# A change to a kernel

A Trainium2 kernel in raw Bass. Each change is traced through the code before it is run; then its result is given, and at the end why.

## The inputs

From the reference program:

~~~python
kernel_name = 'mk_gnn_preln_d4_gnn_r8_22ed6f'
~~~

The reference program's inputs, by name, type and shape:

~~~text
x: float32 [6250, 64]
src: int32 [200000]
dst: int32 [200000]
edge_attr_16: float32 [200000, 16]
edge_attr_8: float32 [200000, 8]
edge_weight: float32 [200000]
L0_gnn_W: float32 [3, 64, 64]
L0_gnn_b: float32 [3, 64]
L1_gnn_W1: float32 [64, 80]
L1_gnn_W2: float32 [64, 64]
L1_gnn_att_l: float32 [64]
L1_gnn_att_r: float32 [64]
L1_gnn_bias: float32 [64]
L1_gnn_ln_gamma: float32 [64]
L1_gnn_ln_beta: float32 [64]
L2_gnn_W1: float32 [136, 64]
L2_gnn_b1: float32 [64]
L2_gnn_W2: float32 [64, 64]
L2_gnn_b2: float32 [64]
L3_gnn_W: float32 [64, 64]
L3_gnn_attn_l: float32 [64]
L3_gnn_attn_r: float32 [64]
L3_gnn_bias: float32 [64]
~~~

## The kernel

This version passes the check below. Parts that the changes do not touch are left out, as marked.

~~~python
import math
from contextlib import ExitStack
import numpy as np
import concourse.bass as bass
from concourse import mybir
F32 = mybir.dt.float32
I32 = mybir.dt.int32
BF16 = mybir.dt.bfloat16
ALU = mybir.AluOpType
ACT = mybir.ActivationFunctionType
AX = mybir.AxisListType
P = 128
N_NODES = 6250
N_EDGES = 200000
D = 64
LAYERS = 3
D16, D8 = 16, 8
T = -(-N_NODES // P)
TP = -(-T // 4) * 4
NB = T + 1
KC = -(-N_EDGES // (P * 32)) * 32
SLAB = 16
GE = 2 * P
BODY = 16
LAG = 8
CA = 4
BODY_A = 8
NGR = KC // 2
NCH = NGR // BODY
NG = -(-(-(-N_EDGES // GE) + T - 1) // BODY) * BODY
PLACED = [2, 3, 5, 9, 15, 15]
ACT_BINS = 28
NS = 2 * 1024
SCHED = 7
SCHED_A = 4
PAY = 32
NO_DST = 8192
W_AT, SRC_AT, DST_AT, E16_AT, E8_AT = 0, 1, 2, 3, 19
ROW = D + 1
NGA = KC // CA
NA = -(-(-(-N_EDGES // (CA * P)) + T - 1) // BODY_A) * BODY_A
ITER_A = NA // BODY_A
RING_A = 8
PEELED_A = 9
RING = 4
COLS = RING * 2 * BODY
ITER = NG // BODY
PASSES = 6
PIECE = BODY
AHEAD = 5
ON_CHIP = 4
ON_CHIP_E = 2
RING_E = 7
SLOTS = 8
TILES_A_STEP = 4
STEPS_N = TP // 4
PAD_TILES = TP - T
NO_SCORE = -2.0 ** 60
BIG = 2.0 ** 100
START = 2.0 ** 90
MAX_NORM = 1.0 - 0.004
ATANH_MAX = math.atanh(MAX_NORM)
LN_EPS = 1e-5
assert 7 * KC <= CA * NA + 2 * NG + BODY * 2 * D8 + COLS * ROW and RING_A * 2 * BODY * ROW <= COLS * ROW + 2 * TP * D + TP * ROW
assert STEPS_N % 2 == 1 and KC % (2 * BODY) == 0 and NCH % RING == 1
assert NCH * BODY_A == NGA and (NCH - PEELED_A) % RING_A == 0 and NA - NGA <= RING_A * BODY_A - 2 * BODY_A
assert P * SCHED_A >= NA + BODY_A and NGA < 512 and ITER_A == NCH + 6
assert NG - NGR <= RING * BODY - BODY and NG - NGR >= T - 1
assert max(PLACED) * 2 * SLAB <= 512 and sum(PLACED) * 2 * SLAB == KC and KC % (2 * SLAB) == 0
assert NS * P >= N_EDGES and P * SCHED >= NG + BODY and P * SCHED >= NGR + 2 * BODY
C_ID, C_TRI, C_IOTA, C_ONE, C_BIN, C_GRP = 0, P, 2 * P, 3 * P, 4 * P, 4 * P + NB
C_GRP_A = C_GRP + SCHED
C_PAD = C_GRP_A + SCHED_A
C_MID = C_PAD + PAD_TILES
C_ROW = C_MID + NB
C_ALL = C_ROW + 1
B_GCN, B_BIAS, B_GAMMA, B_BETA, B_B1, B_B2, B_BIAS3 = 0, 3, 4, 5, 6, 7, 8
N_ROWS = 9
N_SMALL = 40
def need(eng, sem, value):
    if isinstance(value, int) and value <= 0:
        return
    eng.wait_ge(sem, value)
class Own:
    def __init__(self, eng, sem):
        self.eng, self.sem, self.n = eng, sem, 0
    def wait(self):
        need(self.eng, self.sem, self.n)
    def count(self, instruction):
        instruction.then_inc(self.sem, 1)
        self.n = self.n + 1
def build(nc, d, out):
    with ExitStack() as ctx:
        def sb(name, shape, dt=F32):
            return ctx.enter_context(nc.sbuf_tensor(name, shape, dt))
        def sem(name):
            return ctx.enter_context(nc.semaphore(name))
        X = sb("X", [P, TP, D])
        MASK_END, SRCI_END = CA * NA, CA * NA + 2 * NG
        G_START = SRCI_END + BODY * 2 * D8
        UZ_START = G_START + COLS * ROW
        Y_START = UZ_START + 2 * TP * D
        area = sb("area", [P, Y_START + TP * ROW])
        UZ = area[:, UZ_START:Y_START].rearrange("p (h t c) -> p h t c", h=2, c=D)
        U, Z = UZ[:, 0, :, :], UZ[:, 1, :, :]
# ... lines 106 to 121 left out
        SRC = sb("SRC", [P, KC + 2 * BODY], I32)
        EAV = sb("EAV", [P, CA * NA])
        DLA = sb("DLA", [P, CA * NA])
        bucket, mask, signs, rank, dst_raw, pos, pos_hi = (area[:, i * KC:(i + 1) * KC] for i in range(7))
# ... lines 126 to 134 left out
        slab = y_flat[:, 0:2 * SLAB * PAY].rearrange("p (h s c) -> p h s c", h=2, c=PAY)
        slab_pos = sb("slab_pos", [P, 2, SLAB], I32)
# ... lines 137 to 187 left out
        OH = sb("OH", [P, 8, 2, P])
        OHB = sb("OHB", [P, 8, 2, P], BF16)
        OH_A = OH[:, :, :, :].rearrange("p q s c -> p (q s c)").rearrange("p (q s c) -> p q s c", q=4, s=CA)
        OHB_A = OHB[:, :, :, :].rearrange("p q s c -> p (q s c)").rearrange("p (q s c) -> p q s c", q=4, s=CA)
        EL = sb("EL", [P, 8, CA])
        pair = sb("pair", [P, 8, 2])
        E8S = sb("E8S", [P, 8, P], BF16)
        small_ring = {n: sb("r_" + n, [P, 8]) for n in ("dm", "corr", "gm", "a1", "a2")}
        V = sb("V", [P, 4, 2, P])
        V_A = V[:, :, :, :].rearrange("p r s c -> p (r s c)").rearrange("p (r s c) -> p r s c", r=2, s=CA)
        RES = sb("RES", [P, LAG + NA + BODY_A])
        RESw = sb("RESw", [P, BODY_A + LAG])
        DLw = sb("DLw", [P, 2 * BODY])
        u_, w_, arg_ = (sb("e_" + n, [P, 8, CA]) for n in ("u", "w", "arg"))
        oh_flat = OH[:, :, :, :].rearrange("p q s c -> p (q s c)")
        H = oh_flat[:, 0:4 * 2 * D].rearrange("p (r s c) -> p r s c", s=2, c=D)
        RB = oh_flat[:, 8 * D:8 * D + 4 * 3 * ROW].bitcast(BF16).rearrange("p (r s k c) -> p r s k c", s=2, k=3, c=ROW)
        ZR = sb("ZR", [P, 4, 2, ROW])
        ZR_A = ZR[:, :, :, :].rearrange("p r s c -> p (r s c)").rearrange("p (r s c) -> p r s c", r=2, s=CA)
        v_flat = V[:, :, :, :].rearrange("p r s c -> p (r s c)")
        gid = v_flat[:, 0:NG]
        E8P = v_flat.bitcast(BF16).rearrange("p (g k c) -> p g k c", k=8, c=2 * D8)
        e8_flat = v_flat.bitcast(BF16).rearrange("p (g c) -> p g c", c=P)
        e8_rest = prod16
        we_f, we_rest = oh_flat[:, 0:P].rearrange("p (h c) -> p h c", h=2), oh_flat[:, P:2 * P]
        we_parts = oh_flat[:, 2 * P:4 * P].bitcast(BF16).rearrange("p (k c) -> p k c", c=P)
        we_low = oh_flat[:, 4 * P:4 * P + 2]
        E8T = sb("E8T", [P, 4, P], BF16)
        chosen = sb("chosen", [P, ON_CHIP])
        code = OHB[:, :, :, :].rearrange("p q s c -> p (q s c)")[:, 0:ON_CHIP * P]
        tile_rows = [t_.bitcast(BF16) if t_ is v_flat else t_ for t_ in
                     (OHT[:, :, :].rearrange("p r e -> p (r e)"), v_flat)]
        parts_e = [Z[:, :, :].rearrange("p t c -> p (t c)").bitcast(BF16)[:, 0:34 * 3 * D].rearrange("p (t k c) -> p t k c", k=3, c=D),
                   W[:, :].bitcast(BF16)[:, 0:(T - 34) * 3 * D].rearrange("p (t k c) -> p t k c", k=3, c=D)]
        chosen_e = chosen[:, 0:ON_CHIP_E]
        zr_flat = ZR[:, :, :, :].rearrange("p r s c -> p (r s c)").bitcast(BF16)
        oh_tail = oh_flat[:, 8 * D + 4 * 3 * ROW:8 * P * 2].bitcast(BF16)
        code_e = oh_tail[:, 0:ON_CHIP_E * P]
        odd_tiles = list(range(1, T, 2))
        even_tiles = list(range(0, T, 2))
        def tile_hot_e(t):
            r = t % RING_E
            if r < 4:
                return zr_flat[:, r * ON_CHIP_E * P:(r + 1) * ON_CHIP_E * P]
            return oh_tail[:, (r - 3) * ON_CHIP_E * P:(r - 2) * ON_CHIP_E * P]
        def table_part_e(t):
            return (parts_e[0][:, t, :, :] if t < 34 else parts_e[1][:, t - 34, :, :]).rearrange("p k c -> p (k c)")
        def tile_hot(t):
            at = t % SLOTS // 2 * (ON_CHIP * P)
            return tile_rows[t % 2][:, at:at + ON_CHIP * P]
        u_parts = U[:, :, :].rearrange("p t c -> p (t c)").bitcast(BF16).rearrange("p (k t c) -> p k t c", k=2, c=D)
        Z3 = [u_parts[:, 0, :, :], u_parts[:, 1, :, :],
              EAV[:, 0:TP * D // 2].bitcast(BF16).rearrange("p (t c) -> p t c", c=D)]
        bank = [ctx.enter_context(nc.psum_tensor(f"bank{i}", [P, 512], F32)) for i in range(8)]
        ps_x = [bank[0], bank[1]]
        ps_m = [bank[2], bank[7]]
        ps_e = [bank[3], bank[4]]
        ps_a = [bank[5], bank[6]]
        ps_tt = [bank[5], bank[0]]
        ps_ty = [bank[6], bank[1]]
        ps_code = bank[4]
        ps_rows = [bank[2], bank[3], bank[7], bank[0]]
        ps_code_e, ps_rows_e = bank[1], bank[0]
        packed = nc.dram_tensor("packed", (P, NS, PAY), F32).ap()
        e8_items = nc.dram_tensor("e8_items", (P, NG * 2 * D8), F32).ap()
        packed_rows = packed.rearrange("p s c -> (p s) c")
        packed_groups = packed.rearrange("p (g s) c -> p g s c", s=2)
        packed_groups_a = packed.rearrange("p (g s) c -> p g s c", s=CA)
        table = nc.dram_tensor("table", (P * TP, ROW), F32).ap()
        sched_d = nc.dram_tensor("sched_d", (2 * P * SCHED,), I32).ap()
        sched_ad = nc.dram_tensor("sched_ad", (P * SCHED_A,), I32).ap()
        s_const, s_w, s_x, s_dst = sem("s_const"), sem("s_w"), sem("s_x"), sem("s_dst")
        first_rows = sem("first_rows")
        s_gid, win_done = sem("s_gid"), sem("win_done")
        cleared, quads_made = sem("cleared"), sem("quads_made")
        e8_out = [sem("e8_out0"), sem("e8_out1")]
        e8_in, src_in, rows_here = sem("e8_in"), sem("src_in"), sem("rows_here")
        dve_done = sem("dve_done")
        counted, prefixes = sem("counted"), sem("prefixes")
        bucket_made, signs_summed = sem("bucket_made"), sem("signs_summed")
        sched_made, sched_stored, sched_loaded = sem("sched_made"), sem("sched_stored"), sem("sched_loaded")
        pos_made = sem("pos_made")
        slab_in = [sem("slab_in0"), sem("slab_in1")]
        scattered = [sem("scattered0"), sem("scattered1")]
        pack_in = [sem("pack_in0"), sem("pack_in1")]
        unpacked = sem("unpacked")
        w_small = sem("w_small")
        fn_arg, fn_res = sem("fn_arg"), sem("fn_res")
        mm_src, tr_ready = sem("mm_src"), sem("tr_ready")
        blocks_made = sem("blocks_made")
        ut_ready, y_ready, y_copied = sem("ut_ready"), sem("y_ready"), sem("y_copied")
        table_made, table_stored = sem("table_made"), sem("table_stored")
        idx_ready = [sem("idx_ready0"), sem("idx_ready1")]
        gathered = [[sem(f"gathered{h}_{q}") for q in range(BODY)] for h in (0, 1, 2)]
        taken_e, squared_e, tile_made_e, tile_ready_e = sem("taken_e"), sem("squared_e"), sem("tile_made_e"), sem("tile_ready_e")
        chosen_ready_e, code_spread_e, code_ready_e = sem("chosen_ready_e"), sem("code_spread_e"), sem("code_ready_e")
        tile_used_e = sem("tile_used_e")
        go = sem("go")
        oh_ready, el_ready, x_ready = sem("oh_ready"), sem("el_ready"), sem("x_ready")
        mt_ready, v_ready, of_edge = sem("mt_ready"), sem("v_ready"), sem("of_edge")
        a_done, b_done, e_done, h_done = sem("a_done"), sem("b_done"), sem("e_done"), sem("h_done")
        rest_done, split_done = sem("rest_done"), sem("split_done")
        dm_done = sem("dm_done")
        shift_ready, arg_ready, p_ready = sem("shift_ready"), sem("arg_ready"), sem("p_ready")
        zr_ready, agg_ready, acc_done = sem("zr_ready"), sem("agg_ready"), sem("acc_done")
        oht_ready, pre_ready, r_ready = sem("oht_ready"), sem("pre_ready"), sem("r_ready")
        out_made, out_stored = sem("out_made"), sem("out_stored")
        chosen_ready, code_spread, code_ready = sem("chosen_ready"), sem("code_spread"), sem("code_ready")
        tile_ready, tile_used = sem("tile_ready"), sem("tile_used")
        taken = [sem(f"taken{k}") for k in range(ON_CHIP // 2)]
        GCN, ATT, MLP = "gcn", "att", "mlp"
        PLAN = [(GCN, 0), (GCN, NG), (GCN, 2 * NG), (ATT, 0), (MLP, 0), (ATT, NA)]
        SLOPES = {3: 0.01, 5: 0.2}
        def n_items(n):
            return NA if PLAN[n][0] == ATT else NG
        ITEMS_BEFORE = [sum(n_items(m) for m in range(n)) for n in range(PASSES)]
        ROWS_BEFORE = [sum(NGA if PLAN[m][0] == ATT else NGR for m in range(n)) for n in range(PASSES + 1)]
        SHARED = {3: 0, 4: NA, 5: NA + NG}
        WINDOWS = {3: 0, 4: 2 * ITER_A + 1, 5: 2 * ITER_A + 1 + ITER}
        def fetched(n):
            return BODY - {GCN: ON_CHIP, MLP: ON_CHIP_E, ATT: 0}[PLAN[n][0]] // 2
        LANDS = [0, 0, 0, 1, 2, 1]
        def landed(n):
            return 32 * NCH * LANDS[:n].count(LANDS[n])
        def steps(eng, body, lag, on_chip=False):
            for u in range(BODY):
                body(u, 0, on_chip)
            if on_chip:
                with nc.Fori(1, NCH, engines=[eng.engine], hint_back_edge=True) as i:
                    body(None, i, True)
            with nc.Fori(NCH if on_chip else 1, ITER, engines=[eng.engine], hint_back_edge=True) as i:
                body(None, i, False)
            for u in range(lag):
                body(u, ITER, False)
        WORD_OF, FIRST_OF = range(2)
        TOP = T * 1024 + 1023
        def steps_a(eng, body, lag):
            for first in range(2):
                for u in range(BODY_A):
                    body(u, first)
            with nc.Fori(2, ITER_A, engines=[eng.engine], hint_back_edge=True) as i:
                body(None, i)
            for u in range(lag):
                body(u, ITER_A)
        class Tiles:
            def __init__(self, words, bits):
                self.words, self.bits = words, bits
            def __getitem__(self, at):
                return self.words[at] >> self.bits
        class Slots:
            def __init__(self, words):
                self.words = words
            def __getitem__(self, at):
                return self.words[at] & 63
        loads = [0]
        def values(eng, what, n, top):
            loads[0] += 1
            regs = [eng.alloc_register(f"v{loads[0]}_{j}") for j in range(n)]
            eng.load(regs, what)
            return [eng.snap(r, donate=True, min_val=0, max_val=top) for r in regs]
        def items_of(eng, row, i, back, top):
            return values(eng, sched[0:1, row, ds(i * BODY + (LAG - back), BODY + back)], BODY + back, top)
        def quads_of(eng, i):
            return values(eng, quads[0:1, ds(i * (BODY // 4), BODY // 4 + 1)], BODY // 4 + 1, NGR - 1)
        def need_rows(eng, n, quad, u, i):
            if u % 4 == 2 or (u == 0 and isinstance(i, int)):
                eng.wait_ge(rows_here, (quad[(u + 2) // 4 if u else 0] & 1023) + (ROWS_BEFORE[n] + 1))
        def ds(start, size):
            return slice(start, start + size) if isinstance(start, int) else bass.ds(start, size)
        block = ctx.enter_context(nc.Block())
        @block.sync
        def _(sp):
            sp.dma_start(const[:, :], d["constants"]).then_inc(s_const, 16)
            sp.dma_start(dst_raw, d["dst"]).then_inc(s_dst, 16)
            small_loads = [
                (rows[:, :, :], d["rows_b"]),
                (W1_1[:, :], d["w1_1"]), (att_l[:, :], d["att_l"]),
                (att3[:, :], d["att3"]),
            ]
            for h in range(2):
                at = slice(h * D, (h + 1) * D)
                small_loads += [
                    (W0T[at, :, :], d["w0t"]), (W0P[at, :, h, 0:D], d["w0t"]),
                    (W1_1s[:, h, :], d["w1_1"][:, 0:D]), (W3T[:, h, :], d["w3t"]),
                    (RW1[at, h, 0:D], d["w1_2t"]), (RW1[at, h, D + 1:D + 2], d["att_r"]),
                    (RW2[at, h, 0:D], d["w2_1"][0:D, :]), (RW2[at, h, D:2 * D], d["w2_1"][D:2 * D, :]),
                    (W2_2[at, h, :], d["w2_2"]), (RW3[at, h, 0:D], d["w3"]),
                ]
                for k in range(h * D8, P, 2 * D8):
                    small_loads.append((we_f[k:k + D8, h, :], d["w2_1"][2 * D:2 * D + D8, :]))
            sp.wait_ge(cleared, 1)
            for to, what in small_loads:
                sp.dma_start(to, what).then_inc(s_w, 16)
            sp.dma_start(gid, d["group_ids"]).then_inc(s_gid, 16)
            sp.dma_start(X[:, 0:T, :], d["x"]).then_inc(s_x, 16)
            sp.wait_ge(sched_made, 2)
            sp.dma_start(sched_d.rearrange("(r p j) -> p r j", p=P, j=SCHED), sched_i[:, :, :]).then_inc(sched_stored, 16)
            sp.wait_ge(sched_stored, 16)
            sp.dma_start(sched[0:1, :, LAG:LAG + P * SCHED],
                         sched_d.rearrange("(a r n) -> a r n", a=1, r=2)).then_inc(sched_loaded, 16)
            sp.dma_start(sched_ad.rearrange("(p j) -> p j", p=P), sched_ai[:, :]).then_inc(sched_stored, 16)
            sp.wait_ge(sched_stored, 32)
            sp.dma_start(sched_a[0:1, LAG:LAG + P * SCHED_A], sched_ad.rearrange("(a n) -> a n", a=1)).then_inc(sched_loaded, 16)
            sp.wait_ge(pos_made, 1)
            for h in range(2):
                sp.dma_start(slab[:, h, :, :], d["payload"][:, h * SLAB:(h + 1) * SLAB, :]).then_inc(slab_in[h], 16)
                sp.dma_start(slab_pos[:, h, :], pos[:, h * SLAB:(h + 1) * SLAB]).then_inc(slab_in[h], 16)
            for j in range(len(PLACED)):
                sp.wait_ge(pos_made, j + 1)
                with sp.Fori(max(sum(PLACED[:j]), 1), sum(PLACED[:j + 1])) as i:
                    for h in range(2):
                        sp.wait_ge(scattered[h], i * (16 * SLAB))
                        at = i * (2 * SLAB) + h * SLAB
                        sp.dma_start(slab[:, h, :, :], d["payload"][:, bass.ds(at, SLAB), :]).then_inc(slab_in[h], 16)
                        sp.dma_start(slab_pos[:, h, :], pos[:, bass.ds(at, SLAB)]).then_inc(slab_in[h], 16)
            for n in range(PASSES):
                sp.wait_ge(table_made, n + 1)
                sp.dma_start(table.rearrange("(p t) c -> p (t c)", p=P),
                             Y[:, :, :].rearrange("p t c -> p (t c)")).then_inc(table_stored, 16)
                def indices(i, h):
                    if n == 0:
                        sp.wait_ge(src_in, i * (16 * BODY) + 16 * BODY)
                    sp.dma_start(idx[:, h, :], SRC[:, ds(i * (2 * BODY) + BODY * h, BODY)]).then_inc(idx_ready[h], 16)
                def rows_of(i, last):
                    for h in range(2):
                        end = min(BODY // 2 * (h + 1), fetched(n))
                        for q in range(BODY // 2 * h, end):
                            sp.wait_ge(gathered[LANDS[n]][q], i * 32 + (landed(n) + 32))
                            if PLAN[n][0] != ATT or q % 2 == 1:
                                sp.sem_inc(rows_here, 1)
                        if not last:
                            indices(i + 1, h)
                    for q in range(fetched(n), BODY):
                        if PLAN[n][0] == GCN:
                            sp.wait_ge(taken[q - fetched(n)], i + (n * NCH + 1))
                        else:
                            sp.wait_ge(taken_e, i + 1)
                        sp.sem_inc(rows_here, 1)
                for h in range(2):
                    indices(0, h)
                with sp.Fori(0, NCH - 1) as i:
                    rows_of(i, False)
                rows_of(NCH - 1, True)
            sp.wait_ge(out_made, 1)
            full = N_NODES // P
            sp.dma_start(out[0:full * P, :].rearrange("(t p) c -> p t c", p=P), X[:, 0:full, :]).then_inc(out_stored, 16)
            sp.dma_start(out[full * P:N_NODES, :], X[0:N_NODES - full * P, full, :]).then_inc(out_stored, 16)
            sp.wait_ge(out_stored, 32)
        @block.gpsimd
        def _(pool):
            with pool.Fori(0, KC // (2 * SLAB)) as i:
                for h in range(2):
# ... lines 440 to 445 stand in the diff
            for n, (kind, kb) in enumerate(PLAN):
                used, before_n, each, late = {GCN: (agg_ready, ITEMS_BEFORE[n], 1, 0), ATT: (zr_ready, kb, 1, 0),
                                              MLP: (h_done, kb, 3, 2)}[kind]
                pool.wait_ge(table_stored, 16 * (n + 1))
                def gathers(i, slot):
                    for h in range(2):
                        pool.wait_ge(idx_ready[h], i * 16 + 16 * (n * NCH + 1))
                        for q in range(BODY // 2 * h, min(BODY // 2 * (h + 1), fetched(n))):
                            if kind != ATT:
# ... lines 455 to 460 stand in the diff
                                pool.indirect_dma_start(
                                    out=(GA if kind == ATT else G)[:, slot * 2 * BODY + 2 * q + c, :], out_offset=None, in_=table,
                                    in_offset=bass.IndirectOffsetOnAxis(ap=idx[:, h, j:j + 1], axis=0),
                                ).then_inc(gathered[LANDS[n]][q], 16)
                if kind == ATT:
                    for c in range(PEELED_A):
                        gathers(c, c % RING_A)
                    with pool.Fori(0, (NCH - PEELED_A) // RING_A) as i:
                        for k in range(RING_A):
                            gathers(i * RING_A + (PEELED_A + k), (PEELED_A + k) % RING_A)
                    continue
                gathers(0, 0)
                with pool.Fori(0, NCH // RING) as i:
                    for k in range(RING):
                        gathers(i * RING + (k + 1), (k + 1) % RING)
        @block.vector
        def _(v):
            own = Own(v, dve_done)
            asked = [0]
            mm_asked = [0]
            def ask(instruction):
                instruction.then_inc(fn_arg, 1)
                asked[0] += 1
                v.wait_ge(fn_res, asked[0])
            def nodes(tile):
                return tile[:, :]
            def wide(tile):
                return tile[:, :].unsqueeze(2).to_broadcast([P, TP, D])
            def row_of(r):
                return rows[:, r, :].unsqueeze(1).to_broadcast([P, TP, D])
            A, R = small["arg"], small["res"]
            def reduce64(to, what):
                own.wait()
                own.count(v.tensor_reduce(to, what, AX.X, ALU.add))
            def tt(to, a, b, op):
                own.wait()
                own.count(v.tensor_tensor(to, a, b, op))
            def ts(to, a, s1, s2, op0, op1=ALU.bypass):
                own.wait()
                own.count(v.tensor_scalar(to, a, s1, s2, op0, op1))
            def stt(to, a, s, b, op0, op1):
                own.wait()
                own.count(v.scalar_tensor_tensor(to, a, s, b, op0, op1))
            def recip(to, a):
                own.wait()
                own.count(v.reciprocal(to, a))
            def move(to, a):
                return v.tensor_scalar(to, a, 1.0, None, ALU.mult)
            for w in (W0P[:, :, :, :], RW1[:, :, :], RW2[:, :, :], W2_2[:, :, :], RW3[:, :, :]):
                own.count(v.memset(w, 0.0))
            own.wait()
            v.memset(we_f, 0.0).then_inc(cleared, 1)
            v.wait_ge(s_const, 16)
            own.count(v.memset(X[:, T:TP, :], 0.0))
            own.count(v.memset(sched[:, :, :], 0))
            own.count(v.memset(sched_a[:, :], 0))
            own.count(v.memset(rank, 0.0))
            own.count(v.tensor_copy(iota_b[:, :], iota))
            own.count(v.tensor_copy(ident_b[:, :], ident))
            v.wait_ge(s_dst, 16)
            own.count(v.tensor_scalar(pos_hi, dst_raw, 7, None, ALU.logical_shift_right))
            own.wait()
            v.tensor_scalar(bucket, pos_hi, float(T), None, ALU.min).then_inc(bucket_made, 1)
            v.wait_ge(bucket_made, 1)
            low = NB - ACT_BINS
            at0 = own.n
            with v.Fori(0, low) as b:
                own.n = b + at0
                own.wait()
                own.count(v.tensor_scalar(mask, bucket, bins[:, bass.ds(b, 1)], 0.0, ALU.is_equal, ALU.add,
                                          accum_out=cnt[:, bass.ds(b, 1)]))
            own.n = at0 + low
            v.wait_ge(signs_summed, ACT_BINS + 1)
            tt(cnt[:, low:NB], sums[:, low:NB], sums[:, low - 1:NB - 1], ALU.subtract)
            ts(cnt[:, low:NB], cnt[:, low:NB], 0.5, None, ALU.mult)
            own.wait()
            v.tensor_copy(tot[:, :], cnt[:, :]).then_inc(counted, 1)
            v.wait_ge(prefixes, 1)
            own.count(move(tot[:, :], ps_x[0][:, NB:2 * NB]))
            own.wait()
# ... lines 541 to 562 left out
            def item_words(ks, cum_of, bits, top, to):
                n_j = ks.shape[-1]
                by_tile = [P, n_j, T]
                before = before_flat[:, 0:n_j * T].rearrange("p (j t) -> p j t", t=T)
                f0, f1 = sched_f[:, 0, 0:n_j], sched_f[:, 1, 0:n_j]
                tt(before, cum_of[:, 0:T].unsqueeze(1).to_broadcast(by_tile), ks.unsqueeze(2).to_broadcast(by_tile), ALU.is_le)
                reduce64(f0, before)
                tt(before, before, extra[:, 0:T].unsqueeze(1).to_broadcast(by_tile), ALU.mult)
                reduce64(f1, before)
# ... lines 572 to 580 left out
            before = before_flat[:, 0:SCHED * T].rearrange("p (j t) -> p j t", t=T)
            tt(before, floors[:, 0:T].unsqueeze(1).to_broadcast(by_tile), groups.unsqueeze(2).to_broadcast(by_tile), ALU.is_lt)
            tt(before, before, extra[:, 0:T].unsqueeze(1).to_broadcast(by_tile), ALU.mult)
            reduce64(sched_f[:, 0, :], before)
# ... lines 585 to 589 left out
            for units in PLACED:
                c0, c1 = c1, c1 + units * 2 * SLAB
# ... lines 592 to 594 left out
                with v.Fori(0, NB) as b:
# ... lines 596 to 621 left out
            with v.Fori(0, T) as b:
# ... lines 623 to 716 left out
            def run_pass(n):
                kind, kb = PLAN[n]
# ... lines 719 to 735 left out
                def choose(i):
                    need(v, code_spread, i + n * (NCH + 1))
                    at = i * (2 * BODY) + (2 * BODY - ON_CHIP)
                    if n == 0:
                        v.wait_ge(src_in, i * (16 * BODY) + 16 * BODY)
                    move(chosen[:, :], SRC[:, ds(at, ON_CHIP)]).then_inc(chosen_ready, 1)
# ... lines 742 to 748 left out
                def take_rows(i):
                    v.wait_ge(tile_used, i * T + (n * NCH * T + T))
                    need(v, agg_ready, i * BODY + gb)
                    for k in range(ON_CHIP // 2):
                        q = BODY - ON_CHIP // 2 + k
# ... lines 754 to 797 left out
                def add_up(g, r, t):
# ... lines 799 to 801 left out
                    if kind == GCN:
# ... lines 803 to 806 left out
                lag = {GCN: 1, MLP: 7}[kind]
                def step(u, i, t, cols, quad, on_chip):
# ... lines 809 to 813 left out
                    if kind == MLP:
# ... lines 815 to 861 left out
                def windows(i):
                    if kind == GCN:
# ... lines 864 to 866 left out
                    if not last:
                        if kind == MLP:
# ... lines 869 to 871 left out
                def body(u, i, on_chip):
                    for u in range(BODY) if u is None else [u]:
                        if u == 0:
# ... lines 875 to 877 left out
                            if kind != MLP:
# ... lines 879 to 881 left out
                if kind == GCN:
                    choose(0)
                if kind == MLP:
                    choose_e(0)
                clear_sums()
                if n > 0:
# ... lines 888 to 896 left out
                    for lo, hi, on_chip in ((1, NCH, True), (NCH, ITER, False)):
                        with nc.Fori(lo, hi, engines=[v.engine], hint_back_edge=True) as i:
# ... lines 899 to 913 left out
                with v.Fori(1, ITER - AHEAD) as i:
# ... lines 915 to 918 left out
                with v.Fori(ITER - AHEAD, NCH) as i:
                    body(None, i, True)
                with v.Fori(NCH, ITER) as i:
# ... lines 922 to 1268 left out
        def _(a):
# ... lines 1270 to 1342 left out
            def mlp_pass(n):
# ... lines 1344 to 1370 left out
                def body(u, i, on_chip, last=False):
                    if u is None or u == 0:
                        body.quad = quads_of(a, i)
                    for u in range(BODY) if u is None else [u]:
                        if not isinstance(i, int) or 0 <= BODY * i + u - 1 < NG:
                            if u > 0:
                                need_rows(a, n, body.quad, u - 1, i)
                            transposed(i * BODY + (u - 1), (u - 1) % 8)
                        if u == 1 and not last:
                            load_e8(i + 1)
                        if on_chip:
                            if u < BODY - 1:
                                tiles(i, u + 1)
                            if u == BODY - 2:
                                codes(i + 1)
                            if u == BODY - 1:
                                tiles(i + 1, 0)
                a.wait_ge(quads_made, 1)
                for h in range(2):
                    a.wait_ge(e8_out[h], 16 * ITER)
                load_e8(0)
                codes(0)
                tiles(0, 0)
                for u in range(BODY):
                    body(u, 0, True)
                with nc.Fori(1, NCH, engines=[a.engine], hint_back_edge=True) as i:
                    body(None, i, True)
                with nc.Fori(NCH, ITER - 1, engines=[a.engine], hint_back_edge=True) as i:
                    body(None, i, False)
                for u in range(BODY):
                    body(u, ITER - 1, False, last=True)
                body(0, ITER, False, last=True)
            def code_made(n, i):
                a.wait_ge(code_spread, i + (n * (NCH + 1) + 1))
                need(a, tile_ready, i * T + n * NCH * T)
                a.activation(code, ps_code[:, 0:ON_CHIP * P], ACT.Identity, bias=own_row).then_inc(code_ready, 1)
            def codes(n):
                code_made(n, 0)
                with a.Fori(1, NCH + 1) as i:
                    code_made(n, i)
            def second_pass():
                half = BODY_A // 2
                def fetch(j):
                    group = values(a, sched_a[0:1, ds(j * BODY_A + LAG, BODY_A)], BODY_A, T * 512 + 511)
                    for h in range(2):
                        a.wait_ge(unpacked, j * 2 + (2 * ITER + h))
                        for k in range(half):
                            a.dma_start(pack_buf[h][:, CA * k:CA * k + CA, :],
                                        packed_groups_a[:, bass.ds(group[h * half + k] & 511, 1), :, :].rearrange(
                                            "p a s c -> p (a s) c")).then_inc(pack_in[h], 16)
                a.wait_ge(table_made, 2)
                fetch(0)
                code_made(1, 0)
                for j in range(1, 5):
                    fetch(j)
                code_made(1, 1)
                with a.Fori(1, NCH) as i:
                    fetch(i + 4)
                    code_made(1, i + 1)
                for j in range(NCH + 4, ITER_A):
                    fetch(j)
            def first_pass():
                half = BODY // 2
                def fetch(j):
                    group = items_of(a, WORD_OF, j, 0, TOP)
                    for h in range(2):
                        need(a, unpacked, j * 2 + h)
                        need(a, e8_out[h], j * 16)
                        for k in range(half):
                            a.dma_start(pack_buf[h][:, 2 * k:2 * k + 2, :],
                                        packed_groups[:, bass.ds(group[h * half + k] & 1023, 1), :, :].rearrange("p a s c -> p (a s) c")).then_inc(pack_in[h], 16)
                def store_e8(j):
                    for h in range(2):
                        a.wait_ge(pack_in[h], j * (16 * half) + 16 * half)
                        at = ds((j * 2 + h) * (half * 2 * D8), half * 2 * D8)
                        a.dma_start(e8_items[:, at].rearrange("p (s c) -> p s c", c=D8),
                                    pack_buf[h][:, :, E8_AT:E8_AT + D8]).then_inc(e8_out[h], 16)
                def to_groups(i):
                    first = items_of(a, FIRST_OF, i, 0, 2 * NG - 2)
                    need(a, src_in, i * (16 * BODY))
                    for q in range(BODY):
                        a.dma_start(SRC[:, ds(i * (2 * BODY) + 2 * q, 2)],
                                    SRCI[:, bass.ds(first[q], 2)]).then_inc(src_in, 16)
                for h in range(2):
                    a.wait_ge(scattered[h], KC // (2 * SLAB) * 16 * SLAB)
                a.wait_ge(first_rows, 1)
                fetch(0)
                for j in range(AHEAD + 1):
                    store_e8(j)
                    if j < AHEAD:
                        fetch(j + 1)
                    if j == RING - 1:
                        to_groups(0)
                a.wait_ge(unpacked, 2 * AHEAD + 1)
                to_groups(1)
                code_made(0, 0)
                def each(i, fetching):
                    a.wait_ge(unpacked, (i + AHEAD) * 2 + 3)
                    if fetching:
                        fetch(i + AHEAD + 1)
                    to_groups(i + 2)
                    code_made(0, i + 1)
                    if fetching:
                        store_e8(i + AHEAD + 1)
                each(0, True)
                with a.Fori(1, ITER - AHEAD - 1) as i:
                    each(i, True)
                each(ITER - AHEAD - 1, False)
                for i in range(ITER - AHEAD, NCH):
                    to_groups_now = i + 2 <= NCH
                    if to_groups_now:
                        to_groups(i + 2)
                    code_made(0, i + 1)
            a.wait_ge(s_const, 16)
            a.wait_ge(bucket_made, 1)
            for j in range(ACT_BINS + 1):
                b = NB - ACT_BINS - 1 + j
                need(a, signs_summed, j - 1)
                a.activation(signs[:, j % 2, :], bucket, ACT.Sign, scale=-1.0, bias=mids[:, b:b + 1],
                             accum_out=sums[:, b:b + 1]).then_inc(signs_summed, 1)
            serve(ACT.Sqrt, hb_small["r"][:, :], hb_small["arg"][:, :])
            serve(ACT.Tanh, hb_small["t"][:, :], hb_small["norm"][:, :])
            nodes_fn(ACT.Sqrt)
            nodes_fn(ACT.Sqrt)
            for layer in range(LAYERS):
                if layer:
                    node_product(layer, ROW, rows_evicted(Y, U), {}, ACT.Relu)
                    serve(ACT.Sqrt, res3[:, :, :], args3[:, :, :])
                else:
                    node_product(0, ROW, rows_evicted(ACC, Z), {})
                    nodes_fn(ACT.Sqrt)
                nodes_fn(ACT.Tanh)
                nodes_fn(ACT.Sqrt)
                nodes_fn(ACT.Ln)
                if layer == 1:
                    second_pass()
                elif layer:
                    codes(layer)
                else:
                    a.wait_ge(sched_loaded, 32)
                    first_pass()
            serve(ACT.Sqrt, res3[:, 0:2, :], args3[:, 0:2, :])
            nodes_fn(ACT.Tanh)
            node_transposes(3, ACT.Relu)
            att_pass(3)
            nodes_fn(ACT.Sqrt)
            node_transposes(4, ACT.Relu)
            mlp_pass(4)
            node_transposes(5, ACT.Copy)
            node_transposes(6, ACT.Relu)
            att_pass(5)
        @block.tensor
        def _(pe):
            pe.wait_ge(s_const, 16)
            pe.wait_ge(counted, 1)
            pe.matmul(ps_x[0][:, 0:NB], tri, cnt[:, :], start=True, stop=True)
            pe.matmul(ps_x[0][:, NB:2 * NB], ones, cnt[:, :], start=True, stop=True).then_inc(prefixes, 1)
            pe.wait_ge(s_w, 16 * N_SMALL)
            pe.matmul(ps_x[1][:, 0:1], W1_1s[:, :, :].rearrange("p h c -> p (h c)"), att_l[:, :], start=True, stop=True)
            pe.matmul(ps_x[1][:, 8:8 + D16], att_l[:, :].to_broadcast([D, P]), W1_1[:, D:D + D16], start=True, stop=True)
            pe.matmul(ps_x[1][:, 32:34], W3T[:, :, :].rearrange("p h c -> p (h c)"), att3[:, :], start=True,
                      stop=True).then_inc(w_small, 1)
            def node_product(m, weight, n, source=U):
                def transposed(i, b):
                    need(pe, ut_ready, STEPS_N * m + i - 1)
                    for k in range(2):
                        pair = source[:, 4 * i + 2 * k:4 * i + 2 * k + 2, :].rearrange("p t c -> p (t c)")
                        o = pe.matmul(ps_tt[b][:, k * P:(k + 1) * P], pair, ident, start=True, stop=True)
# ... lines 1539 to 1557 left out
            def gcn_pass(n):
                def spread(i):
                    pe.wait_ge(chosen_ready, i + (n * (NCH + 1) + 1))
                    need(pe, code_ready, i + n * (NCH + 1))
                    for c in range(ON_CHIP):
# ... lines 1563 to 1565 left out
                def rows_from_table(i, u):
                    if u == 0:
                        for k in range(ON_CHIP // 2):
                            need(pe, taken[k], i + n * NCH)
                    for tile in range(u * TILES_A_STEP, min((u + 1) * TILES_A_STEP, T)):
                        pe.wait_ge(tile_ready, i * T + (n * NCH * T + tile + 1))
                        for c in range(ON_CHIP):
# ... lines 1573 to 1737 left out
def kernel(x, src, dst, edge_attr_16, edge_attr_8, edge_weight, L0_gnn_W, L0_gnn_b, L1_gnn_W1, L1_gnn_W2,
# ... lines 1739 to 1747 left out
    payload = np.zeros((P * KC, PAY), np.int32)
    payload[N_EDGES:, DST_AT] = NO_DST
    payload[N_EDGES:, SRC_AT] = T * P + np.arange(P * KC - N_EDGES) % (PAD_TILES * P)
# ... lines 1751 to 1758 left out
    arrays = {
        "constants": constants(),
        "group_ids": np.broadcast_to(np.arange(NG, dtype=np.float32), (P, NG)),
        "payload": payload.view(np.float32).reshape(P, KC, PAY),
        "dst": payload[:, DST_AT].reshape(P, KC),
# ... lines 1764 to 1772 left out
    d = {k: nc.dram_tensor("in_" + k, v.shape, mybir.dt.from_np(v.dtype), kind="ExternalInput").ap() for k, v in arrays.items()}
    out = nc.dram_tensor("out", (N_NODES, D), F32, kind="ExternalOutput").ap()
# ... lines 1775 to 1777 left out
~~~

## The check

Each version is built for the chip and then run in the instruction-level simulator with its race detector on. The run must end, and the outputs must be finite and agree with the reference within bounds. A version can fail by a data race, a semaphore race, a deadlock, NaN or inf, wrong values, a read of memory that it has not written, or a refusal by the build. The simulator fills memory that was never written with NaN and refuses most reads of bytes that still belong to an earlier tile.

## Change 1, to the kernel above

~~~diff
--- before.py
+++ after.py
@@ -440,6 +440,9 @@
                     pool.wait_ge(slab_in[h], i * 32 + 32)
                     pool.sem_inc(go, 1)
                     for c in range(SLAB):
+                        if c > 3:
+                            pool.wait_ge(scattered[h], i * (16 * SLAB) + 16 * (c - 3))
+                            pool.sem_inc(go, 1)
                         pool.indirect_dma_start(
                             out=packed_rows, out_offset=bass.IndirectOffsetOnAxis(ap=slab_pos[:, h, c:c + 1], axis=0),
                             in_=slab[:, h, c, :], in_offset=None).then_inc(scattered[h], 16)
@@ -455,6 +458,11 @@
                                 need(pool, used, i * (BODY * each) + ((before_n + q - BODY + 1) * each - late))
                             elif q % 2 == 0:
                                 need(pool, used, i * BODY_A + (before_n + q // 2 - 2 * BODY_A + 1))
+                            before = q - 2 if q >= 2 else q - 2 + fetched(n)
+                            alone = kind == GCN and ON_CHIP % 2 == 1 and before == fetched(n) - 1
+                            each_chunk = 16 if alone else 32
+                            need(pool, gathered[LANDS[n]][before],
+                                 i * each_chunk + (landed(n) * each_chunk // 32 + (each_chunk if q >= 2 else 0)))
                             pool.sem_inc(go, 1)
                             for c in range(2):
                                 j = 2 * q - BODY * h + c
~~~

### Trace

1. The diff, hunk by hunk.
 - Hunk 1: in the Pool scatter loop, for c = 4..15, it adds a wait on `scattered[h]` for `i * (16 * SLAB) + 16 * (c - 3)` and a `pool.sem_inc(go, 1)`. It touches `scattered[0]`, `scattered[1]` and `go`.
 - Hunk 2: in `gathers`, before each pair of indirect gathers, it adds a wait on `gathered[LANDS[n]][before]`. It touches `gathered` only, and no buffer, bank or shape changes.

2. Constants. KC = 49 * 32 = 1568, so the scatter loop runs i = 0..48 and NGR = 784, NCH = 49. `fetched(n)` is 14 for GCN, 16 for ATT and 15 for MLP. `landed(n)` is 0, 1568, 3136 for n = 0, 1, 2; 0 for n = 3; 0 for n = 4; 1568 for n = 5.

3. Hunk 2, GCN n = 0. At i = 0, q = 0 and 1, `before` is 12 and 13 with value 0, so `need` emits nothing. At q = 2, `before` = 0 and the value is 32: both gathers c = 0, 1 of q = 0. At i = 1, q = 0, `before` = 12 and the value is 32, the total of chunk 0. At i = 48, q = 13, `before` = 11 and the value is 48*32 + 32 = 1568, again the full total. `alone` is False because ON_CHIP is 4.

4. Can hunk 2 wait on a value that is never reached, across passes? At n = 1, i = 0, q = 0 the value is 1568, which `gathered[0][12]` reaches after 49 chunks of 32. MLP at i = 1, q = 0 uses `before` = 13 with value 32, and 13 lies below 15. ATT n = 5 at i = 0, q = 0 uses `before` = 14 with value 1568, left by n = 3. All the increments come from DMAs that Pool issued earlier, so no cycle arises.

5. Can different increments meet a hunk 2 wait? The next increment of `gathered[..][before]` is issued by Pool itself after the wait, and the value equals the sum of everything issued on that semaphore. The SP wait `i * 32 + (landed(n) + 32)` keeps its meaning, since no DMA was added. This hunk closes on that full total.

6. Hunk 1, liveness. At i = 0, h = 0, c = 4, DMAs 0..3 are issued, which will bring 64; the wait asks 16. At c = 15 it asks 192, with 240 issued. At i = 48, c = 15 it asks 12288 + 192 = 12480, with 12528 issued. The scatters depend only on `slab_in[h]`, already at its total, so no hang follows. The extra `go` increments meet no printed wait.

7. Hunk 1, who supplies the 16? At c = 4 up to four DMAs are in flight, and all carry `.then_inc(scattered[h], 16)`. The wait for 16 does not cover the 64 issued. Does queue order make it the increment of DMA 0? The Trainium skill, "DMA: Bandwidth & Descriptors", states that completion is not FIFO per issuing engine, and that two DMAs in flight on one semaphore let a threshold pass on a mixture of their per-engine increments. So DMA 0, 1, 2 or 3, or pieces of several, can meet it. The same holds at c = 9 in a middle trip: i = 20 asks 5120 + 96 = 5216 while 5120 + 144 can arrive.

8. Does another printed wait pin those increments? The SP waits `sp.wait_ge(scattered[h], i * (16 * SLAB))`, and `slab_in[h]` holds Pool until that reload, so iteration boundaries are exact totals. Inside a group of 16 nothing separates the increments: the new wait is the only one, and it always leaves three DMAs outstanding. At c = 5, value 32 with five issued is no better.

9. Does the ambiguity break data? The slab is reloaded only after the full 256, and ACT waits for `KC // (2 * SLAB) * 16 * SLAB` = 12544 before fetching `packed`. The new waits protect no buffer. Values stay right and no memory race appears. The fault is the wait itself: which increments satisfy it is undetermined.

10. Comparison with the rest of the code, as a check on step 7. `to_groups` waits `i * (16 * BODY)` before issuing more on `src_in`; `sched_stored` is waited at 16 before the second store; gathers use one semaphore per q. Each of those waits asks for everything issued on its semaphore so far. Hunk 1's wait does not.

11. Weighing. Hunk 2 is clean. Hunk 1 is met first, at i = 0, h = 0, c = 4, on every build. The remaining doubt is whether the detector treats scatters on one Pool queue as ordered; the skill page gives no such order. The forecast is a semaphore race on `scattered[0]`.

Verdict before the run: it fails with a semaphore race (chance of passing: 20 in 100).

### Result

The version failed with a semaphore race.

~~~text
SemaphoreRace: Pool (I-907) waits for semaphore $125 scattered0 >= 16, which can be met by Pool (I-892) (incremented it to 16) and also by Pool (I-901) (incremented it to 64): on hardware the wait may pass after either.
~~~

## Trying a fix

Step 7 found it: at i = 0, h = 0, c = 4, `scattered0 >= 16` can be met by I-892, which made it 16, or I-901, which made it 64. The threshold must equal everything issued; `16 * c` at every fourth scatter does, keeping the bound of four in flight per half.

~~~diff
--- before.py
+++ after.py
@@ -441,6 +441,6 @@
                     pool.sem_inc(go, 1)
                     for c in range(SLAB):
-                        if c > 3:
-                            pool.wait_ge(scattered[h], i * (16 * SLAB) + 16 * (c - 3))
+                        if c > 3 and c % 4 == 0:
+                            pool.wait_ge(scattered[h], i * (16 * SLAB) + 16 * c)
                             pool.sem_inc(go, 1)
                         pool.indirect_dma_start(
~~~

At c = 4, 8 and 12 the waits ask for 64, 128 and 192 above `i * (16 * SLAB)`, exactly what has been issued, and later scatters follow the wait in Pool order. None can hang, since every counted scatter is already issued. The totals for SP and ACT stay 256 per trip and 12544. The remaining risk is a fault in the `gathered` waits that the early stop hid; their thresholds also recount to full totals. Chance of passing: 90 in 100.

The patched version passed the check.

The run confirms that waits for 64, 128 and 192 are unambiguous; the patched version was not run on a chip. The patch cures the fault. It gives up the sliding window: scatters drain fully at c = 4, 8 and 12, with no throttle wait between those points. "The threshold must equal everything issued" is too strong: surplus increments ordered after the counted ones would be safe. The `gathered` waits passed together with this repair.

## Why change 1 failed

Among equal DMA increments like these, a surplus one is safe for a wait only when it is ordered after that wait or after the increments it counts. At c = 4 the wait for 16 counts one scatter, while three more were issued before it on the same semaphore. The Trainium skill, "DMA: Bandwidth & Descriptors", states that completion is not FIFO per issuing engine, so those three are ordered neither after the wait nor after the counted scatter.

On a chip the ambiguous wait guards no bytes: slab reload and the first fetch of `packed` still wait for full totals (256i and 12544). Only the throttle on scatters in flight becomes loose, and the passing kernel had no such throttle. Chip behaviour was not run.

The trace in hindsight. The forecast was right. Steps 7 and 8 decided it: the threshold lies below what is in flight on one semaphore, and no wait inside the group separates the increments. The result settles the doubt of step 11: for this wait, the checker does not order the increments that these scatters make on `scattered0`. The failing run did not test step 5 on the gathers, but the patched version keeps those waits and passes. Step 6 can speak only of printed waits on `go`.

To carry over. When a wait is added to limit DMAs in flight, compare its value with everything already issued on that semaphore; if it asks for less than that total, and nothing orders the surplus increments after the counted ones, either wait for the total at group boundaries, or use one semaphore per in-flight slot and recompute every other wait on the old one.
